# A change to a kernel

A Trainium2 kernel in raw Bass. Each change is traced through the code before it is run; then its result is given, and at the end why.

## The inputs

From the reference program:

~~~python
kernel_name = 'mk_recurrent_d2_jaxref_r8_09d4a2'
~~~

The reference program's inputs, by name, type and shape:

~~~text
L0_attn_x: float32 [1, 1024, 256]
L0_attn_wq: float32 [256, 16, 128]
L0_attn_wk: float32 [256, 16, 128]
L0_attn_wv: float32 [256, 16, 128]
L0_attn_wo: float32 [16, 128, 256]
L0_attn_q_scale: float32 [128]
L0_attn_k_scale: float32 [128]
L0_ffn_router_w: float32 [32, 256]
L0_ffn_e_bias: float32 [32]
L0_ffn_W_gate: float32 [32, 256, 128]
L0_ffn_W_up: float32 [32, 256, 128]
L0_ffn_W_down: float32 [32, 128, 256]
L0_ffn_shared_gate: float32 [256, 256]
L0_ffn_shared_up: float32 [256, 256]
L0_ffn_shared_down: float32 [256, 256]
L1_attn_Wq: float32 [256, 128]
L1_attn_Wk: float32 [256, 128]
L1_attn_Wkg1: float32 [256, 16]
L1_attn_Wkg2: float32 [16, 128]
L1_attn_bkg2: float32 [128]
L1_attn_Wv: float32 [256, 256]
L1_attn_Wg: float32 [256, 256]
L1_attn_bg: float32 [256]
L1_attn_Wo: float32 [256, 256]
L1_attn_ln1_w: float32 [256]
L1_attn_ln2_w: float32 [256]
L1_attn_W1: float32 [256, 704]
L1_attn_W3: float32 [256, 704]
L1_attn_W2: float32 [704, 256]
L1_ffn_router_w: float32 [256, 64]
L1_ffn_router_bias: float32 [64]
L1_ffn_wg: float32 [64, 256, 64]
L1_ffn_wu: float32 [64, 256, 64]
L1_ffn_wd: float32 [64, 64, 256]
L1_ffn_swg: float32 [2, 256, 256]
L1_ffn_swu: float32 [2, 256, 256]
L1_ffn_swd: float32 [2, 256, 256]
~~~

## The kernel

This version passes the check below. Parts that the changes do not touch are left out, as marked.

~~~python
import concourse.bass as bass
import numpy as np
from concourse import mybir
from contextlib import ExitStack
F32 = mybir.dt.float32
F16 = mybir.dt.float16
ALU = mybir.AluOpType
ACT = mybir.ActivationFunctionType
AX = mybir.AxisListType
P = 128
T = 1024
NT = T // P
D = 256
DC = D // P
HALF = 512
LN_EPS = 1e-5
H, HD = 16, 128
RMS_EPS0 = 1e-6
WSCALE = 64.0
E0, NG0, GE0, TKG0, K0, I0 = 32, 8, 4, 3, 4, 128
CAP = int(np.ceil(1.25 * T / E0))
# ... lines 22 to 25 left out
GH, GK, GV = 16, 8, 16
# ... lines 27 to 29 left out
E1, F1, K1 = 64, 64, 4
# ... lines 31 to 33 left out
class Chain:
    def __init__(self, engine, done):
        self.engine, self.done, self.count = engine, done, 0
    def __call__(self, instruction):
        self.count += 1
        instruction.then_inc(self.done, 1)
        self.engine.wait_ge(self.done, self.count)
# ... lines 41 to 45 left out
def identities(nc, env):
    ident, ident16 = env["sb"]("ident", [P, P], F32), env["sb"]("ident16", [P, P], F16)
    env.update(ident=ident, ident16=ident16)
    done = env["sem"]("ident_done")
    with nc.Block() as block:
        @block.gpsimd
        def _(pool):
            chain = Chain(pool, done)
            for m in (ident, ident16):
# ... lines 55 to 57 left out
def band(pool, chain, out, first, pattern, channel_multiplier, width):
    chain(pool.memset(out, 1.0))
    chain(pool.affine_select(out=out, in_=out, compare_op=ALU.is_ge, fill=0.0, base=first, pattern=pattern,
                             channel_multiplier=channel_multiplier))
    chain(pool.affine_select(out=out, in_=out, compare_op=ALU.is_ge, fill=0.0, base=width - 1 - first,
                             pattern=[[-step, n] for step, n in pattern], channel_multiplier=-channel_multiplier))
def mixture_masks(nc, env, sb):
    ones16 = sb("ones16", [P, P], F16)
    upper16 = sb("upper16", [P, P], F16)
    steps = sb("steps", [P, CAP], F32)
    slot_expert = sb("slot_expert", [P, ST, E0], F32)
    env.update(ones16=ones16, upper16=upper16, steps=steps, slot_expert=slot_expert)
    done = env["sem"]("masks_done")
    with nc.Block() as block:
        @block.gpsimd
        def _(pool):
# ... lines 74 to 77 left out
            chain(pool.iota(steps[:, :], [[1, CAP]], base=1, channel_multiplier=0,
                            allow_small_or_imprecise_dtypes=True))
            band(pool, chain, slot_expert[:, :, :], 0, [[P, ST], [-CAP, E0]], 1, CAP)
def head_masks(nc, env, sb):
    spread = sb("spread", [P, GK, P], F16)
    gather_h = sb("gather_h", [P, GK, P], F32)
    env.update(spread=spread, gather_h=gather_h)
    done = env["sem"]("head_masks_done")
    with nc.Block() as block:
        @block.gpsimd
        def _(pool):
# ... lines 89 to 95 stand in the diff
        mv = local.enter_context(nc.sbuf_tensor(tag + "_mv", [P, NT, 2], F32))
        var = local.enter_context(nc.sbuf_tensor(tag + "_var", [P, NT], F32))
        std = local.enter_context(nc.sbuf_tensor(tag + "_std", [P, NT], F32))
        inv = local.enter_context(nc.sbuf_tensor(tag + "_inv", [P, NT], F32))
        stats_done, mv_done, var_ready, std_ready = (sem(tag + s) for s in ("_st", "_mv", "_var", "_std"))
        inv_done, xn_ready, xT_ready, evac_done = (sem(tag + s) for s in ("_inv", "_xn", "_xT", "_ev"))
        with nc.Block() as block:
            @block.vector
            def _(dve):
# ... lines 105 to 116 left out
                for n in range(NT):
                    dve.tensor_scalar(xn[:, n, :], x[:, n, :], mv[:, n, 0:1], inv[:, n:n + 1],
                                      ALU.subtract, ALU.mult).then_inc(xn_ready, 1)
            @block.scalar
            def _(act):
                act.wait_ge(var_ready, 1)
                act.activation(std[:, :], var[:, :], ACT.Sqrt).then_inc(std_ready, 1)
                for n in range(NT):
                    act.wait_ge(xT_ready, n + 1)
                    act.activation(xnT[:, :, n * P:(n + 1) * P],
                                   psum[:, n % 2, 0:D].rearrange("p (c t) -> p c t", c=DC),
                                   ACT.Copy).then_inc(evac_done, 1)
            @block.tensor
            def _(pe):
                for n in range(NT):
                    pe.wait_ge(xn_ready, n + 1)
# ... lines 133 to 140 stand in the diff
    with nc.Block() as block:
        @block.vector
        def _(dve):
            for i, (x, high, low) in enumerate(pairs):
                dve.tensor_copy(high, x).then_inc(done, 1)
                dve.wait_ge(done, i + 1)
                dve.tensor_tensor(low, x, high, ALU.subtract)
def top_k_mask(dve, chain, scores, k, best, named, replaced, mask):
# ... lines 149 to 156 left out
def route0(nc, env, router_w, e_bias):
    sem, psum, ident = env["sem"], env["psum"], env["ident"]
    xnT, ones16, upper16, steps = env["xnT"], env["ones16"], env["upper16"], env["steps"]
    member, wk_h, wk_l = env["member"], env["wk_h"], env["wk_l"]
    with ExitStack() as local:
        def tmp(name, shape, dt=F32):
            return local.enter_context(nc.sbuf_tensor("r0_" + name, shape, dt))
        rw, rwT, bias = tmp("rw", [E0, D]), tmp("rwT", [P, DC, E0]), tmp("bias", [P, E0])
# ... lines 165 to 169 left out
        sel16 = tmp("sel16", [P, NT, E0], F16)
        w, wsum, winv = tmp("w", [P, NT, E0]), tmp("wsum", [P, NT]), tmp("winv", [P, NT])
        keep, place = tmp("keep", [P, NT, E0]), tmp("place", [P, NT, E0])
        loaded = [sem("r0_ld0"), sem("r0_ld1")]
# ... lines 174 to 178 left out
        with nc.Block() as block:
            @block.sync
            def _(sp):
                sp.dma_start(rw[:, :], router_w).then_inc(loaded[0], 16)
                sp.dma_start(bias[:, :], e_bias.partition_broadcast(P)).then_inc(loaded[1], 16)
            @block.tensor
            def _(pe):
                pe.wait_ge(loaded[0], 16)
                for c in range(DC):
                    last = pe.transpose(turned[:, c, :], rw[:, c * P:(c + 1) * P], ident[0:E0, 0:E0])
                last.then_inc(rwT_ready, 1)
                pe.wait_ge(rwT_done, 1)
                for n in range(NT):
                    for c in range(DC):
                        last = pe.matmul(logits[:, n, :], xnT[:, c, n * P:(n + 1) * P], rwT[:, c, :],
# ... lines 194 to 202 left out
            def _(act):
                act.wait_ge(rwT_ready, 1)
                act.activation(rwT[:, :, :], turned, ACT.Copy).then_inc(rwT_done, 1)
# ... lines 206 to 208 left out
            def _(dve):
                chain = Chain(dve, dve_done)
                dve.wait_ge(prob_ready, 1)
                dve.wait_ge(loaded[1], 16)
                chain(dve.tensor_tensor(sc[:, :, :], prob[:, :, :], bcast(bias[:, :], 1, NT), ALU.add))
                pair = sc[:, :, :].rearrange("p n (g a b) -> p (n g) a b", a=2, b=2)
                chain(dve.tensor_tensor(hi2[:, :, :], pair[:, :, :, 0], pair[:, :, :, 1], ALU.max))
                chain(dve.tensor_tensor(lo2[:, :, :], pair[:, :, :, 0], pair[:, :, :, 1], ALU.min))
# ... lines 217 to 240 left out
                chain(dve.tensor_tensor(wk_l[:, :, :], w[:, :, :], wk_h[:, :, :], ALU.subtract))
                for n in range(NT):
                    chain(dve.tensor_tensor(member[:, n, :, :], bcast(place[:, n, :], 2, CAP),
                                            bcast(steps[:, :], 1, E0), ALU.is_equal))
def experts0(nc, env, w_gate, w_up, w_down):
    sem, psum = env["sem"], env["psum"]
# ... lines 247 to 250 left out
    with ExitStack() as local:
        def tmp(name, shape, dt=F32):
            return local.enter_context(nc.sbuf_tensor("e0_" + name, shape, dt))
# ... lines 254 to 257 left out
        with nc.Block() as block:
            @block.tensor
            def _(pe):
                for c in range(DC):
                    for k, (at, size) in enumerate(cuts):
                        bank = c * len(cuts) + k
                        for n in range(NT):
                            slots = member[:, n, :, :].rearrange("p e c -> p (e c)")[:, at:at + size]
# ... lines 266 to 277 left out
            def _(act):
                for c in range(DC):
                    for k, (at, size) in enumerate(cuts):
                        bank = c * len(cuts) + k
                        act.wait_ge(gathered, bank + 1)
                        act.activation(xgT[:, c, at:at + size], psum[:, bank, 0:size], ACT.Copy).then_inc(xg_done, 1)
# ... lines 284 to 290 left out
        wd = [tmp(f"wd{b}", [P, D]) for b in range(2)]
# ... lines 292 to 296 left out
        gu_ready, silu_done, h_ready, y_ready, y_done = (sem("e0_" + s) for s in ("gu", "si", "h", "y", "yd"))
# ... lines 298 to 349 left out
def combine0(nc, env, shared_gate, shared_up, shared_down):
    sem, psum, ident = env["sem"], env["psum"], env["ident"]
    member, yT, w_slot, xnT, gate0 = (env[k] for k in ("member", "yT", "w_slot", "xnT", "gate0"))
    ident16 = env["ident16"]
    IC = IS // P
    with ExitStack() as local:
        def tmp(name, shape, dt=F32):
            return local.enter_context(nc.sbuf_tensor("c0_" + name, shape, dt))
# ... lines 358 to 361 left out
        loaded = [sem(f"c0_ld{i}") for i in range(3)]
        wT_ready, wT_done, gu_ready, silu_done, h_ready = (sem("c0_" + s) for s in ("wT", "wTd", "gu", "si", "h"))
# ... lines 364 to 408 left out
        y_ready, yh_done, yl_done, m_ready, m_done, o_ready, o_done = (
            sem("c1_" + s) for s in ("y", "yh", "yl", "m", "md", "o", "od"))
        mcuts = [(0, 8), (8, ST - 8)]
        with nc.Block() as block:
            @block.tensor
            def _(pe):
# ... lines 415 to 420 left out
                for n in range(NT):
                    slots = member[:, n, :, :].rearrange("p e c -> p (e c)")
                    for k, (at, size) in enumerate(mcuts):
                        step = 2 * n + k
# ... lines 425 to 467 left out
def mixture0(nc, env, w):
    with ExitStack() as local:
        def tmp(name, shape, dt=F32):
            return local.enter_context(nc.sbuf_tensor(name, shape, dt))
# ... lines 472 to 482 left out
def store_tokens(nc, env, tag, out, tile):
    stored = env["sem"](tag + "_stored")
# ... lines 485 to 489 left out
def attention0(nc, env, w):
    sem, psum, ident, ident16 = env["sem"], env["psum"], env["ident"], env["ident16"]
# ... lines 492 to 505 left out
    KT = NT
    PROB = 4096.0
    S_BANK, T_BANK, O_BANK, SIDE_BANKS = 0, 4, 6, (7, 6)
    with ExitStack() as local:
        def tmp(name, shape, dt=F32):
            return local.enter_context(nc.sbuf_tensor("a0_" + name, shape, dt))
        wf = [tmp(f"wf{b}", [P, DC, 3, HD]) for b in range(2)]
        w_h = [tmp(f"wh{b}", [P, DC, 3, HD], F16) for b in range(2)]
        w_l = [tmp(f"wl{b}", [P, DC, 3, HD], F16) for b in range(2)]
# ... lines 515 to 530 left out
        w_loaded = [sem(f"a0_wld{b}") for b in range(2)]
# ... lines 532 to 546 left out
        with nc.Block() as block:
# ... lines 548 to 562 left out
            def _(pool):
# ... lines 564 to 572 left out
                def split_weights(t, b, loads):
# ... lines 574 to 577 left out
                    flat, high = (x.rearrange("p c j d -> p (c j d)") for x in (wf[b][:, :, :, :], w_h[b][:, :, :, :]))
# ... lines 579 to 594 left out
                def split_parts(t, b):
                    later = not isinstance(t, int) or t >= 2
                    kinds = [(i, kind, g) for i, (kind, g) in enumerate(SIDE) if kind != "qk"]
                    for k, (i, kind, g) in enumerate(kinds):
                        pool.wait_ge(side_free, NS * t + i + 1)
                        if kind == "turn":
                            if g == 0 and later:
                                pool.wait_ge(s_ready, QT * (t - 1))
                            at = (slice(None), g // 2, slice((g % 2) * HALF, (g % 2 + 1) * HALF))
                            whole, high, low = qkT_f[at], qkT_h[b][at], qkT_l[b][at]
                        else:
                            if g == 0 and later:
                                pool.wait_ge(pv_ready, 2 * t - 2)
                            whole, high, low = (x[:, 4 * g:4 * g + 4, :].rearrange("p n d -> p (n d)")
# ... lines 609 to 624 left out
            def _(pe):
                def side(t, s, b):
# ... lines 627 to 638 left out
                    else:
# ... lines 640 to 643 left out
                        for k in range(tiles):
                            n = g * tiles + k
                            dst = out[:, k * cols:(k + 1) * cols]
                            for c in range(DC):
                                xh, xl = (x[:, c, n * P:(n + 1) * P] for x in (xT_h, xT_l))
                                wh, wl = (x[b][:, c, j0:j1, :].rearrange("p j d -> p (j d)") for x in (w_h, w_l))
# ... lines 650 to 722 left out
            def _(act):
                def side(t, s, b):
# ... lines 725 to 736 left out
                    elif kind == "turn":
                        j, at = g // 2, (g % 2) * HALF
                        if g == 0 and (later or t > 0):
                            act.wait_ge(qkT_ready, 4 * t)
                        act.activation(qkT_f[:, j, at:at + HALF], bank, ACT.Copy,
                                       scale=qk_scale[:, j:j + 1]).then_inc(side_free, 1)
                    else:
                        if g == 0 and (later or t > 0):
                            act.wait_ge(v_ready, 2 * t)
                        act.activation(v_f[:, 4 * g:4 * g + 4, :].rearrange("p n d -> p (n d)"), bank, ACT.Copy,
                                       scale=1.0 / WSCALE).then_inc(side_free, 1)
# ... lines 748 to 754 left out
                def turned(t, m):
# ... lines 756 to 759 left out
                    src = psum[:, T_BANK:T_BANK + 2, :].rearrange("p a (k q) -> p a k q", k=KT)
# ... lines 761 to 792 left out
            def _(dve):
# ... lines 794 to 819 left out
                def outputs(t, g):
                    dve.wait_ge(o_high, 2 * t + g + 1)
                    at = (slice(None), bass.ds(t, 1), slice(g * HALF, (g + 1) * HALF))
# ... lines 823 to 841 left out
def project0(nc, env, w):
    sem, psum = env["sem"], env["psum"]
    oT_h, oT_l, x, gate0 = (env[k] for k in ("oT_h", "oT_l", "x", "gate0"))
    with ExitStack() as local:
        def tmp(name, shape, dt=F32):
            return local.enter_context(nc.sbuf_tensor("p0_" + name, shape, dt))
        HQ = 4
        wf = [tmp(f"wf{b}", [P, HQ, D]) for b in range(2)]
        wo_h, wo_l = tmp("wo_h", [P, H, D], F16), tmp("wo_l", [P, H, D], F16)
        sg = [tmp(f"sg{b}", [P, D]) for b in range(2)]
        loaded = [sem(f"p0_ld{b}") for b in range(2)]
        wh_ready, w_ready, y_ready, sg_ready, x_ready = (sem("p0_" + s) for s in ("wh", "w", "y", "sg", "x"))
        wo = w["L0_attn_wo"].rearrange("h d e -> d h e")
        with nc.Block() as block:
# ... lines 856 to 862 left out
            def _(act):
                for q in range(H // HQ):
                    act.wait_ge(loaded[q % 2], 16 * (q // 2 + 1))
                    act.activation(wo_h[:, q * HQ:(q + 1) * HQ, :], wf[q % 2][:, :, :], ACT.Copy,
                                   scale=WSCALE).then_inc(wh_ready, 1)
# ... lines 868 to 894 left out
def gated_linear_attention(nc, env, w):
    sem, psum, ident = env["sem"], env["psum"], env["ident"]
    xn, s1 = env["xn"], env["s1"]
    KD = GH * GK
    G1 = 16
    FT = -(-HID // P)
    with ExitStack() as outer:
        def keep(name, shape, dt=F32):
            return outer.enter_context(nc.sbuf_tensor("g1_" + name, shape, dt))
# ... lines 904 to 910 left out
        def rms_turned(tag, source, which, xT):
            ss_done, ms_done, rt_done, inv_done, xr_ready, t_ready, evac = (
# ... lines 913 to 949 left out
        with ExitStack() as local:
            def tmp(name, shape, dt=F32):
                return local.enter_context(nc.sbuf_tensor("g1_" + name, shape, dt))
# ... lines 953 to 958 left out
            loads = [(wq, w["L1_attn_Wq"]), (wk, w["L1_attn_Wk"]), (wg1, w["L1_attn_Wkg1"]), (wv, w["L1_attn_Wv"]),
                     (wg, w["L1_attn_Wg"])]
            w_loaded = [sem(f"g1_wl{i}") for i in range(len(loads) + 3)]
# ... lines 962 to 976 left out
            q_ready, mid_ready, mid_done, z_ready, v_ready, g_ready = (sem("g1_" + s) for s in ("q", "m", "md", "z", "v", "g"))
# ... lines 978 to 1059 left out
            STEPS = 2 * GK
            with nc.Block() as block:
# ... lines 1062 to 1104 left out
                def _(act):
                    for cv in range(2):
                        act.wait_ge(o_step, 8 * (cv + 1))
                        act.activation(oT[:, cv, :], psum[:, 4 + 2 * cv:6 + 2 * cv, :].rearrange("p a b -> p (a b)"),
                                       ACT.Copy).then_inc(oT_done, 1)
            t_ready, o_done = sem("g3_t"), sem("g3_o")
            with nc.Block() as block:
                @block.tensor
                def _(pe):
                    for n in range(NT):
# ... lines 1115 to 1118 left out
                        last.then_inc(t_ready, 1)
                @block.scalar
                def _(act):
                    for n in range(NT):
                        act.wait_ge(t_ready, n + 1)
                        act.activation(o[:, n, :].rearrange("p (h c d) -> p c d h", c=2, d=8),
                                       psum[:, n % 2, 0:D].rearrange("p (c d h) -> p c d h", c=2, d=8), ACT.Copy).then_inc(o_done, 1)
        with ExitStack() as local:
            def tmp(name, shape, dt=F32):
                return local.enter_context(nc.sbuf_tensor("g4_" + name, shape, dt))
# ... lines 1129 to 1132 left out
            wo_loaded, dve_done, sq_done, rt_done, og_ready, t_ready, evac, y_ready, s_done = (
                sem("g4_" + s) for s in ("wl", "d", "sq", "rt", "og", "t", "e", "y", "s"))
            oh = o[:, :, :].rearrange("p n (h d) -> p (n h) d", h=GH)
            with nc.Block() as block:
# ... lines 1137 to 1140 left out
                def _(dve):
# ... lines 1142 to 1144 left out
                    chain(dve.tensor_tensor(oh, oh, bcast(mean[:, :], 2, GV), ALU.subtract))
# ... lines 1146 to 1152 left out
                    for n in range(NT):
                        dve.wait_ge(y_ready, n + 1)
                        dve.tensor_tensor(s1[:, n, :], psum[:, 2 + n % 2, 0:D], xn[:, n, :], ALU.add).then_inc(s_done, 1)
                @block.scalar
                def _(act):
# ... lines 1158 to 1161 left out
                    for n in range(NT):
                        act.wait_ge(t_ready, n + 1)
                        act.activation(ogT[:, :, n * P:(n + 1) * P], psum[:, n % 2, 0:D].rearrange("p (c t) -> p c t", c=DC),
                                       ACT.Copy).then_inc(evac, 1)
                @block.tensor
                def _(pe):
                    pe.wait_ge(og_ready, 1)
                    pe.wait_ge(wo_loaded, 16)
                    for n in range(NT):
                        if n >= 2:
                            pe.wait_ge(evac, n - 1)
                        for c in range(DC):
                            last = pe.transpose(psum[:, n % 2, c * P:(c + 1) * P], o[:, n, c * P:(c + 1) * P], ident[:, :])
                        last.then_inc(t_ready, 1)
                    for n in range(NT):
# ... lines 1177 to 1182 left out
                        last.then_inc(y_ready, 1)
        with ExitStack() as local:
            def tmp(name, shape, dt=F32):
                return local.enter_context(nc.sbuf_tensor("m1_" + name, shape, dt))
# ... lines 1187 to 1192 left out
            loaded = [sem(f"m1_l{i}") for i in range(4)]
            gu_ready, silu_done, h_ready, y_ready, y_done = (sem("m1_" + s) for s in ("gu", "si", "h", "y", "yd"))
            with nc.Block() as block:
                @block.sync
                def _(sp):
                    sp.dma_start(w1[:, :, :], w["L1_attn_W1"].rearrange("(c p) n -> p c n", p=P)).then_inc(loaded[0], 16)
                    sp.dma_start(w3[:, :, :], w["L1_attn_W3"].rearrange("(c p) n -> p c n", p=P)).then_inc(loaded[1], 16)
                    sp.dma_start(w2[:, 0:FT - 1, :], w["L1_attn_W2"][0:(FT - 1) * P, :].rearrange("(f p) n -> p f n", p=P)).then_inc(loaded[2], 16)
                    sp.dma_start(w2[0:REST, FT - 1, :], w["L1_attn_W2"][(FT - 1) * P:HID, :]).then_inc(loaded[3], 16)
                steps = [(f, half) for f in range(FT) for half in range(2)]
                @block.tensor
                def _(pe):
                    pe.wait_ge(loaded[0], 16)
                    pe.wait_ge(loaded[1], 16)
                    for s, (f, half) in enumerate(steps):
                        rows = min(P, HID - f * P)
                        if s >= 2:
                            pe.wait_ge(h_ready, s - 1)
# ... lines 1211 to 1214 left out
                        last.then_inc(gu_ready, 1)
                    pe.wait_ge(h_ready, len(steps))
                    pe.wait_ge(loaded[2], 16)
                    pe.wait_ge(loaded[3], 16)
                    for n in range(NT):
# ... lines 1220 to 1225 left out
                        last.then_inc(y_ready, 1)
                @block.scalar
                def _(act):
                    for s, (f, half) in enumerate(steps):
                        rows = min(P, HID - f * P)
                        act.wait_ge(gu_ready, s + 1)
                        if s >= 2:
                            act.wait_ge(h_ready, s - 1)
                        act.activation(sg[0:rows, s % 2, :], psum[0:rows, 2 * (s % 2), :], ACT.Silu).then_inc(silu_done, 1)
                @block.vector
                def _(dve):
                    for s, (f, half) in enumerate(steps):
                        rows = min(P, HID - f * P)
                        dve.wait_ge(silu_done, s + 1)
                        dve.tensor_tensor(hT[0:rows, f, half * HALF:(half + 1) * HALF], psum[0:rows, 2 * (s % 2) + 1, :],
                                          sg[0:rows, s % 2, :], ALU.mult).then_inc(h_ready, 1)
                    for n in range(NT):
                        dve.wait_ge(y_ready, n + 1)
                        dve.tensor_tensor(s1[:, n, :], s1[:, n, :], psum[:, 4 + n % 4, 0:D], ALU.add).then_inc(y_done, 1)
def route1(nc, env, router_w, router_bias, comb_dram):
    sem, psum, ident, xnT = env["sem"], env["psum"], env["ident"], env["xnT"]
    with ExitStack() as local:
        def tmp(name, shape, dt=F32):
            return local.enter_context(nc.sbuf_tensor("r1_" + name, shape, dt))
        rw, bias = tmp("rw", [P, DC, E1]), tmp("bias", [P, E1])
        es, er, sel = tmp("es", [P, NT, E1 + 8]), tmp("er", [P, NT, E1 + 8]), tmp("sel", [P, NT, E1])
        best, named = tmp("best", [P, NT, 8]), tmp("named", [P, NT, 8])
        shifted, prob, comb = tmp("shifted", [P, NT, E1]), tmp("prob", [P, NT, E1]), tmp("comb", [P, NT, E1])
        top, total = tmp("top", [P, NT]), tmp("total", [P, NT])
        combT = tmp("combT", [E1, T])
        loaded = [sem(f"r1_ld{i}") for i in range(2)]
        logits_ready, dve_done, exp_ready, comb_ready, t_ready, ct_ready, stored = (
            sem("r1_" + s) for s in ("lg", "d", "ex", "cb", "t", "ct", "st"))
        logits = psum[:, 0, :].rearrange("p (n e) -> p n e", n=NT)
# ... lines 1260 to 1266 stand in the diff
                sp.wait_ge(stored, 16)
            @block.tensor
            def _(pe):
                pe.wait_ge(loaded[0], 16)
                for n in range(NT):
                    for c in range(DC):
                        last = pe.matmul(logits[:, n, :], xnT[:, c, n * P:(n + 1) * P], rw[:, c, :],
# ... lines 1274 to 1276 left out
                for n in range(NT):
                    last = pe.transpose(psum[0:E1, 2 + n // 4, (n % 4) * P:(n % 4 + 1) * P], comb[:, n, :], ident[:, :])
                last.then_inc(t_ready, 1)
            @block.scalar
            def _(act):
                act.wait_ge(dve_done, 2)
                act.activation(prob[:, :, :], shifted[:, :, :], ACT.Exp).then_inc(exp_ready, 1)
                act.wait_ge(t_ready, 1)
                act.activation(combT[:, :], psum[0:E1, 2:4, :].rearrange("p a b -> p (a b)"), ACT.Copy).then_inc(ct_ready, 1)
            @block.vector
            def _(dve):
                chain = Chain(dve, dve_done)
                dve.wait_ge(logits_ready, 1)
                dve.wait_ge(loaded[1], 16)
                chain(dve.reduce_max(top[:, :], logits, AX.X))
                chain(dve.tensor_tensor(shifted[:, :, :], logits, bcast(top[:, :], 2, E1), ALU.subtract))
# ... lines 1293 to 1298 left out
                chain(dve.tensor_tensor(prob[:, :, :], prob[:, :, :], bcast(total[:, :], 2, E1), ALU.mult))
                chain(dve.tensor_tensor(prob[:, :, :], prob[:, :, :], sel[:, :, :], ALU.mult))
                chain(dve.reduce_sum(total[:, :], prob[:, :, :], AX.X))
                chain(dve.reciprocal(total[:, :], total[:, :]))
                dve.tensor_tensor(comb[:, :, :], prob[:, :, :], bcast(total[:, :], 2, E1), ALU.mult).then_inc(comb_ready, 1)
def mixture1(nc, env, w, out):
    sem, psum, ident = env["sem"], env["psum"], env["ident"]
# ... lines 1306 to 1312 stand in the diff
        def tmp(name, shape, dt=F32):
# ... lines 1314 to 1322 stand in the diff
        h_h = [tmp(f"hh{b}", [P, HALF], F16) for b in range(4)]
        h_l = [tmp(f"hl{b}", [P, HALF], F16) for b in range(4)]
# ... lines 1325 to 1420 stand in the diff
                        pe.wait_ge(g_ready, n - 1)
                    for c in range(DC):
                        last = pe.transpose(psum[:, 4 + n % 2, c * P:(c + 1) * P], yT[:, c, n * P:(n + 1) * P], ident[:, :])
# ... lines 1424 to 1438 stand in the diff
                    hs = 2 * s + half
                    act.wait_ge(h_ready, hs + 1)
# ... lines 1441 to 1463 stand in the diff
                        last = act.activation(yT[:, c, half * HALF:(half + 1) * HALF], psum[:, 2 * c + half, :], ACT.Copy,
                                              scale=1.0 / WSCALE)
                    last.then_inc(y_ready, 1)
                for n in range(NT):
                    act.wait_ge(t_ready, n + 1)
                    if n >= 2:
                        act.wait_ge(p_ready, n - 1)
                    act.activation(gate1[n % 2][:, :], psum[:, 4 + n % 2, 0:D], ACT.Silu).then_inc(g_ready, 1)
            @block.gpsimd
            def _(pool):
                with pool.Fori(0, PAIRS // 2) as i:
                    for b in range(2):
                        for half in range(2):
                            pool.wait_ge(silu_ready, 2 * (2 * i + b + 2) + half + 1)
                            if half == 0:
                                pool.wait_ge(cb_loaded[b], 32 * i + 32)
                            pool.tensor_tensor(sg[half][:, :], sg[half][:, :], cb[b][:, half * HALF:(half + 1) * HALF],
# ... lines 1481 to 1490 stand in the diff
                        dve.wait_ge(mixed, hs - 3)
                    else:
                        dve.wait_ge(silu_ready, hs + 1)
                    if not (isinstance(s, int) and s == 0):
                        dve.wait_ge(hl_ready, hs - 1)
                    dve.scalar_tensor_tensor(hf[half][:, :], psum[:, 5 + 2 * half, :], 1.0 / WSCALE, sg[half][:, :],
                                             ALU.mult, ALU.mult).then_inc(h_ready, 1)
                def low(s, b, half):
                    hs = 2 * s + half
# ... lines 1500 to 1514 stand in the diff
                    dve.wait_ge(p_ready, n + 1)
                    dve.tensor_tensor(x[:, n, :], x[:, n, :], prod[n % 2][:, :], ALU.add).then_inc(x_ready, 1)
    store_tokens(nc, env, "out", out, x)
def program(nc, w, out):
    with ExitStack() as ctx:
        def sb(name, shape, dt):
            return ctx.enter_context(nc.sbuf_tensor(name, shape, dt))
        in_use = []
        def sem(name):
            in_use.append(nc.alloc_semaphore(name=name))
            return in_use[-1]
        env = {"sem": sem, "sb": sb}
        env["psum"] = ctx.enter_context(nc.psum_tensor("psum", [P, 8, HALF], F32))
# ... lines 1528 to 1534 left out
        with ExitStack() as layer0:
            def tmp(name, shape, dt):
                return layer0.enter_context(nc.sbuf_tensor(name, shape, dt))
            env["gate0"] = tmp("gate0", [P, NT, D], F32)
            env["xT_h"], env["xT_l"] = tmp("xT_h", [P, DC, T], F16), tmp("xT_l", [P, DC, T], F16)
            with ExitStack() as norm:
                env["xn"] = norm.enter_context(nc.sbuf_tensor("xn0", [P, NT, D], F32))
                env["xnT"] = xnT = norm.enter_context(nc.sbuf_tensor("xnT0", [P, DC, T], F32))
                layer_norm(nc, env, "ln0", x, env["xn"], xnT)
                split16(nc, env, "xT0", [(xnT[:, :, :], env["xT_h"][:, :, :], env["xT_l"][:, :, :])])
                mixture0(nc, env, w)
            env["oT_h"], env["oT_l"] = tmp("oT_h", [P, H, T], F16), tmp("oT_l", [P, H, T], F16)
            attention0(nc, env, w)
            project0(nc, env, w)
        nc.clear_and_free_semaphores(in_use)
# ... lines 1550 to 1556 stand in the diff
    + ["L0_ffn_" + k for k in ("router_w", "e_bias", "W_gate", "W_up", "W_down", "shared_gate", "shared_up", "shared_down")] \
    + ["L1_attn_" + k for k in ("Wq", "Wk", "Wkg1", "Wkg2", "bkg2", "Wv", "Wg", "bg", "Wo", "ln1_w", "ln2_w", "W1", "W3", "W2")] \
    + ["L1_ffn_" + k for k in ("router_w", "router_bias", "wg", "wu", "wd", "swg", "swu", "swd")]
def kernel(**inputs):
    import concourse.bacc as bacc
    from concourse.bass_utils import run_bass_kernel_spmd
    nc = bacc.Bacc("TRN2", target_bir_lowering=False, num_devices=1)
    arrays, aps = {}, {}
# ... lines 1565 to 1572 left out
~~~

## The check

Each version is built for the chip and then run in the instruction-level simulator with its race detector on. The run must end, and the outputs must be finite and agree with the reference within bounds. A version can fail by a data race, a semaphore race, a deadlock, NaN or inf, wrong values, a read of memory that it has not written, or a refusal by the build. The simulator fills memory that was never written with NaN and refuses most reads of bytes that still belong to an earlier tile.

## Change 1, to the kernel above

~~~diff
--- before.py
+++ after.py
@@ -89,7 +89,7 @@
             chain = Chain(pool, done)
             band(pool, chain, spread[:, :, :], 0, [[GH * GK, GK], [1, P]], -GK, GK)
             band(pool, chain, gather_h[:, :, :], 0, [[GH * GK, GK], [-GK, P]], 1, GK)
-def layer_norm(nc, env, tag, x, xn, xnT):
+def layer_norm(nc, env, tag, x, xn, xnT, interleaved=False):
     sem, ident, psum = env["sem"], env["ident"], env["psum"]
     with ExitStack() as local:
         stats = local.enter_context(nc.sbuf_tensor(tag + "_stats", [P, NT, 6], F32))
@@ -133,8 +133,8 @@
                     if n >= 2:
                         pe.wait_ge(evac_done, n - 1)
                     for c in range(DC):
-                        last = pe.transpose(psum[:, n % 2, c * P:(c + 1) * P], xn[:, n, c * P:(c + 1) * P],
-                                            ident[:, :])
+                        channels = xn[:, n, c::DC] if interleaved else xn[:, n, c * P:(c + 1) * P]
+                        last = pe.transpose(psum[:, n % 2, c * P:(c + 1) * P], channels, ident[:, :])
                     last.then_inc(xT_ready, 1)
 def split16(nc, env, tag, pairs):
     done = env["sem"](tag + "_high")
@@ -1260,7 +1260,7 @@
         with nc.Block() as block:
             @block.sync
             def _(sp):
-                sp.dma_start(rw[:, :, :], router_w.rearrange("(c p) e -> p c e", p=P)).then_inc(loaded[0], 16)
+                sp.dma_start(rw[:, :, :], router_w.rearrange("(p c) e -> p c e", p=P)).then_inc(loaded[0], 16)
                 sp.dma_start(bias[:, :], router_bias.partition_broadcast(P)).then_inc(loaded[1], 16)
                 sp.wait_ge(ct_ready, 1)
                 sp.dma_start(comb_dram, combT[:, :]).then_inc(stored, 16)
@@ -1306,7 +1306,6 @@
     xnT, x, s1 = env["xnT"], env["x"], env["s1"]
     PAIRS = E1 // 2
     STEPS = PAIRS + SH1 // P
-    NW = 3 * DC
     comb_dram = nc.dram_tensor("comb_by_expert", [E1, T], F32, kind="Internal").ap()
     route1(nc, env, w["L1_ffn_router_w"], w["L1_ffn_router_bias"], comb_dram)
     with ExitStack() as local:
@@ -1314,9 +1313,12 @@
             return local.enter_context(nc.sbuf_tensor("e1_" + name, shape, dt))
         xT_h, xT_l = tmp("xTh", [P, DC, T], F16), tmp("xTl", [P, DC, T], F16)
         split16(nc, env, "e1_x", [(xnT[:, :, :], xT_h[:, :, :], xT_l[:, :, :])])
-        wf = [tmp(f"wf{b}", [P, NW, P]) for b in range(2)]
-        w_h = [tmp(f"wh{b}", [P, NW, P], F16) for b in range(2)]
-        w_l = [tmp(f"wl{b}", [P, NW, P], F16) for b in range(2)]
+        gu_f = [tmp(f"guf{b}", [P, 2, 2, DC, F1]) for b in range(2)]
+        gu_h = [tmp(f"guh{b}", [P, 2, DC, P], F16) for b in range(2)]
+        gu_l = [tmp(f"gul{b}", [P, 2, DC, P], F16) for b in range(2)]
+        dn_f = [tmp(f"dnf{b}", [P, DC, P]) for b in range(2)]
+        dn_h = [tmp(f"dnh{b}", [P, DC, P], F16) for b in range(2)]
+        dn_l = [tmp(f"dnl{b}", [P, DC, P], F16) for b in range(2)]
         cb = [tmp(f"cb{b}", [P, T]) for b in range(2)]
         sg = [tmp(f"sg{b}", [P, HALF]) for b in range(2)]
         hf = [tmp(f"hf{b}", [P, HALF]) for b in range(2)]
@@ -1325,96 +1327,108 @@
         yT = tmp("yT", [P, DC, T])
         gate1 = [tmp(f"gate{b}", [P, D]) for b in range(2)]
         prod = [tmp(f"prod{b}", [P, D]) for b in range(2)]
-        w_loaded = [sem(f"e1_wl{b}") for b in range(2)]
+        gu_loaded = [sem(f"e1_gl{b}") for b in range(2)]
+        dn_loaded = [sem(f"e1_dl{b}") for b in range(2)]
         cb_loaded = [sem(f"e1_cl{b}") for b in range(2)]
-        (wh_ready, w_ready, gu_ready, silu_ready, mixed, h_ready, hh_ready, hl_ready, down_done, y_ready,
-         t_ready, g_ready, p_ready, x_ready, stored) = (sem("e1_" + s) for s in (
-             "wh", "w", "gu", "si", "mi", "h", "hh", "hl", "dn", "y", "t", "g", "p", "x", "st"))
-        LOADS = 5 * 16
+        (guh_ready, gul_ready, dnh_ready, dnl_ready, gu_ready, silu_ready, mixed, h_ready, hh_ready, hl_ready,
+         down_done, y_ready, t_ready, g_ready, p_ready, x_ready) = (sem("e1_" + s) for s in (
+             "gh", "gl", "dh", "dl", "gu", "si", "mi", "h", "hh", "hl", "dn", "y", "t", "g", "p", "x"))
+        GU_LOADS = 2 * 16
         wg, wu, wd = (w["L1_ffn_" + k] for k in ("wg", "wu", "wd"))
         swg, swu, swd = (w["L1_ffn_" + k] for k in ("swg", "swu", "swd"))
-        def steps(engine, step):
-            for s in range(2):
-                step(s, s, False)
-            with engine.Fori(0, PAIRS // 2) as i:
-                for b in range(2):
-                    step(2 * i + 2 + b, b, True)
-            for s in range(STEPS - 2, STEPS):
-                step(s, s % 2, False)
         with nc.Block() as block:
             @block.sync
             def _(sp):
-                def load_shared(q, b):
+                def load_shared_gate_up(q, b):
                     e, at = q // 2, (q % 2) * P
                     for j, src in enumerate((swg, swu)):
-                        for c in range(DC):
-                            sp.dma_start(wf[b][:, DC * j + c, :], src[e, c * P:(c + 1) * P, at:at + P]).then_inc(w_loaded[b], 16)
-                    sp.dma_start(wf[b][:, 2 * DC:, :].rearrange("p c d -> p (c d)"), swd[e, at:at + P, :]).then_inc(w_loaded[b], 16)
-                def load_routed(pair, b):
+                        sp.dma_start(gu_f[b][:, j, :, :, :].rearrange("p e c f -> p (e c f)").rearrange("p (c f) -> p c f", c=DC),
+                                     src[e, :, at:at + P].rearrange("(p c) f -> p c f", p=P)).then_inc(gu_loaded[b], 16)
+                def load_shared_down(q, b):
+                    e, at = q // 2, (q % 2) * P
+                    sp.dma_start(dn_f[b][:, :, :].rearrange("p c d -> p (c d)"), swd[e, at:at + P, :]).then_inc(dn_loaded[b], 16)
+                def load_gate_up(pair, b):
                     for j, src in enumerate((wg, wu)):
-                        for c in range(DC):
-                            sp.dma_start(wf[b][:, DC * j + c, :].rearrange("p (e f) -> p e f", e=2),
-                                         src[bass.ds(2 * pair, 2), c * P:(c + 1) * P, :].rearrange("e p f -> p e f"))\
-                              .then_inc(w_loaded[b], 16)
-                    sp.dma_start(wf[b][:, 2 * DC:, :].rearrange("p c d -> p (c d)"),
-                                 wd[bass.ds(2 * pair, 2), :, :].rearrange("e f d -> (e f) d")).then_inc(w_loaded[b], 16)
+                        sp.dma_start(gu_f[b][:, j, :, :, :].rearrange("p e c f -> p e (c f)"),
+                                     src[bass.ds(2 * pair, 2), :, :].rearrange("e (p c) f -> p e (c f)", p=P))\
+                          .then_inc(gu_loaded[b], 16)
+                def load_down(pair, b):
+                    sp.dma_start(dn_f[b][:, :, :].rearrange("p c d -> p (c d)"),
+                                 wd[bass.ds(2 * pair, 2), :, :].rearrange("e f d -> (e f) d")).then_inc(dn_loaded[b], 16)
                 def load_comb(pair, b):
                     for e in range(2):
                         sp.dma_start(cb[b][e * F1:(e + 1) * F1, :],
                                      comb_dram[bass.ds(2 * pair + e, 1), :].rearrange("o t -> (o t)").partition_broadcast(F1))\
                           .then_inc(cb_loaded[b], 16)
                 for b in range(2):
-                    load_shared(b, b)
+                    load_shared_gate_up(b, b)
+                    load_shared_down(b, b)
+                for b in range(2):
                     load_comb(b, b)
                 for b in range(2):
-                    sp.wait_ge(w_ready, b + 1)
-                    load_routed(b, b)
+                    sp.wait_ge(gul_ready, b + 1)
+                    load_gate_up(b, b)
+                    sp.wait_ge(dnl_ready, b + 1)
+                    load_down(b, b)
                 with sp.Fori(0, PAIRS // 2 - 1) as i:
                     for b in range(2):
-                        sp.wait_ge(w_ready, 2 * i + b + 3)
-                        load_routed(2 * i + b + 2, b)
                         sp.wait_ge(mixed, 2 * (2 * i + b) + 2)
                         load_comb(2 * i + b + 2, b)
+                        sp.wait_ge(gul_ready, 2 * i + b + 3)
+                        load_gate_up(2 * i + b + 2, b)
+                        sp.wait_ge(dnl_ready, 2 * i + b + 3)
+                        load_down(2 * i + b + 2, b)
                 for b in range(2):
-                    sp.wait_ge(w_ready, PAIRS + b + 1)
-                    load_shared(2 + b, b)
+                    sp.wait_ge(gul_ready, PAIRS + b + 1)
+                    load_shared_gate_up(2 + b, b)
+                    sp.wait_ge(dnl_ready, PAIRS + b + 1)
+                    load_shared_down(2 + b, b)
             @block.tensor
             def _(pe):
                 def gate_up(s, b, half):
                     hs = 2 * s + half
                     if half == 0:
-                        pe.wait_ge(w_ready, s + 1)
-                    if not (isinstance(s, int) and hs < 2):
+                        pe.wait_ge(gul_ready, s + 1)
+                    if not (isinstance(s, int) and s == 0):
                         pe.wait_ge(h_ready, hs - 1)
                     cols = slice(half * HALF, (half + 1) * HALF)
                     for j in range(2):
                         out = psum[:, 4 + 2 * half + j, :]
                         for c in range(DC):
-                            wh, wl = w_h[b][:, DC * j + c, :], w_l[b][:, DC * j + c, :]
+                            wh, wl = gu_h[b][:, j, c, :], gu_l[b][:, j, c, :]
                             pe.matmul(out, wh, xT_h[:, c, cols], start=(c == 0), stop=False)
                             pe.matmul(out, wh, xT_l[:, c, cols], start=False, stop=False)
                             last = pe.matmul(out, wl, xT_h[:, c, cols], start=False, stop=(c == DC - 1))
                     last.then_inc(gu_ready, 1)
                 def down(s, b, half, first=False, end=False):
                     hs = 2 * s + half
+                    if half == 0:
+                        pe.wait_ge(dnl_ready, s + 1)
                     pe.wait_ge(hl_ready, hs + 1)
                     hh, hl = h_h[2 * b + half][:, :], h_l[2 * b + half][:, :]
                     for c in range(DC):
                         out = psum[:, 2 * c + half, :]
-                        wh, wl = w_h[b][:, 2 * DC + c, :], w_l[b][:, 2 * DC + c, :]
+                        wh, wl = dn_h[b][:, c, :], dn_l[b][:, c, :]
                         pe.matmul(out, wh, hh, start=first, stop=False)
                         pe.matmul(out, wh, hl, start=False, stop=False)
                         last = pe.matmul(out, wl, hh, start=False, stop=end)
                     last.then_inc(down_done, 1)
-                def step(s, b, routed):
-                    first = isinstance(s, int) and s == 0
+                gate_up(0, 0, 0)
+                gate_up(0, 0, 1)
+                for half in range(2):
+                    gate_up(1, 1, half)
+                    down(0, 0, half, first=True)
+                with pe.Fori(0, PAIRS // 2) as i:
+                    for b in range(2):
+                        for half in range(2):
+                            gate_up(2 * i + 2 + b, b, half)
+                            down(2 * i + 1 + b, 1 - b, half)
+                for s in range(STEPS - 2, STEPS):
                     for half in range(2):
-                        gate_up(s, b, half)
-                        if not first:
-                            down(s - 1, 1 - b, half, isinstance(s, int) and s == 1)
-                steps(pe, step)
+                        gate_up(s, s % 2, half)
+                        down(s - 1, (s - 1) % 2, half)
                 for half in range(2):
-                    down(STEPS - 1, (STEPS - 1) % 2, half, False, True)
+                    down(STEPS - 1, (STEPS - 1) % 2, half, end=True)
                 for n in range(NT):
                     pe.wait_ge(y_ready, n // 4 + 1)
                     if n >= 2:
@@ -1424,15 +1438,27 @@
                     last.then_inc(t_ready, 1)
             @block.scalar
             def _(act):
-                def split_high(s, b, loads):
-                    act.wait_ge(w_loaded[b], LOADS * loads)
+                def gate_up_high(s, b, loads, routed):
+                    act.wait_ge(gu_loaded[b], GU_LOADS * loads)
+                    if not (isinstance(s, int) and s < 2):
+                        act.wait_ge(gu_ready, 2 * s - 2)
+                    if routed:
+                        for j in range(2):
+                            last = act.activation(gu_h[b][:, j, :, :].rearrange("p c (e f) -> p e c f", e=2), gu_f[b][:, j, :, :, :],
+                                                  ACT.Copy, scale=WSCALE)
+                    else:
+                        last = act.activation(gu_h[b][:, :, :, :].rearrange("p j c n -> p (j c n)"),
+                                              gu_f[b][:, :, :, :, :].rearrange("p j e c f -> p (j e c f)"), ACT.Copy, scale=WSCALE)
+                    last.then_inc(guh_ready, 1)
+                def down_high(s, b, loads):
+                    act.wait_ge(dn_loaded[b], 16 * loads)
                     if not (isinstance(s, int) and s < 2):
                         act.wait_ge(down_done, 2 * s - 2)
-                    act.activation(w_h[b][:, :, :], wf[b][:, :, :], ACT.Copy, scale=WSCALE).then_inc(wh_ready, 1)
-                def silu(s, b, half, routed):
+                    act.activation(dn_h[b][:, :, :], dn_f[b][:, :, :], ACT.Copy, scale=WSCALE).then_inc(dnh_ready, 1)
+                def silu(s, b, half):
                     hs = 2 * s + half
                     act.wait_ge(gu_ready, hs + 1)
-                    if not (isinstance(s, int) and hs < 2):
+                    if not (isinstance(s, int) and s == 0):
                         act.wait_ge(h_ready, hs - 1)
                     act.activation(sg[half][:, :], psum[:, 4 + 2 * half, :], ACT.Silu, scale=1.0 / WSCALE).then_inc(silu_ready, 1)
                 def high(s, b, half):
@@ -1441,23 +1467,28 @@
                     if not (isinstance(s, int) and s < 2):
                         act.wait_ge(down_done, hs - 3)
                     act.activation(h_h[2 * b + half][:, :], hf[half][:, :], ACT.Copy).then_inc(hh_ready, 1)
-                split_high(0, 0, 1)
-                split_high(1, 1, 1)
-                for s in range(2):
-                    for half in range(2):
-                        silu(s, s, half, False)
-                        high(s, s, half)
-                    split_high(s + 2, s, 2)
-                with act.Fori(0, PAIRS // 2) as i:
-                    for b in range(2):
-                        for half in range(2):
-                            silu(2 * i + 2 + b, b, half, True)
-                            high(2 * i + 2 + b, b, half)
-                        split_high(2 * i + 4 + b, b, i + 3)
-                for s in range(STEPS - 2, STEPS):
-                    for half in range(2):
-                        silu(s, s % 2, half, False)
-                        high(s, s % 2, half)
+                def step(s, b, gate_up=None, down=None):
+                    silu(s, b, 0)
+                    high(s, b, 0)
+                    silu(s, b, 1)
+                    if gate_up is not None:
+                        gate_up_high(s + 2, b, *gate_up)
+                    high(s, b, 1)
+                    if down is not None:
+                        down_high(s + 1, 1 - b, down)
+                gate_up_high(0, 0, 1, False)
+                down_high(0, 0, 1)
+                gate_up_high(1, 1, 1, False)
+                step(0, 0, (2, True), 1)
+                step(1, 1, (2, True), 2)
+                with act.Fori(0, PAIRS // 2 - 1) as i:
+                    step(2 * i + 2, 0, (i + 3, True), i + 2)
+                    step(2 * i + 3, 1, (i + 3, True), i + 3)
+                LAST = PAIRS // 2 + 2
+                step(STEPS - 4, 0, (LAST, False), LAST - 1)
+                step(STEPS - 3, 1, (LAST, False), LAST)
+                step(STEPS - 2, 0, None, LAST)
+                step(STEPS - 1, 1)
                 act.wait_ge(down_done, 2 * STEPS)
                 for half in range(2):
                     for c in range(DC):
@@ -1481,10 +1512,22 @@
                                                ALU.mult).then_inc(mixed, 1)
             @block.vector
             def _(dve):
-                def split_low(s, b):
-                    dve.wait_ge(wh_ready, s + 1)
-                    dve.scalar_tensor_tensor(w_l[b][:, :, :], wf[b][:, :, :], WSCALE, w_h[b][:, :, :],
-                                             ALU.mult, ALU.subtract).then_inc(w_ready, 1)
+                def gate_up_low(s, b, routed):
+                    dve.wait_ge(guh_ready, s + 1)
+                    if routed:
+                        for j in range(2):
+                            order = "p c (e f) -> p e c f"
+                            last = dve.scalar_tensor_tensor(gu_l[b][:, j, :, :].rearrange(order, e=2), gu_f[b][:, j, :, :, :], WSCALE,
+                                                            gu_h[b][:, j, :, :].rearrange(order, e=2), ALU.mult, ALU.subtract)
+                    else:
+                        last = dve.scalar_tensor_tensor(gu_l[b][:, :, :, :].rearrange("p j c n -> p (j c n)"),
+                                                        gu_f[b][:, :, :, :, :].rearrange("p j e c f -> p (j e c f)"), WSCALE,
+                                                        gu_h[b][:, :, :, :].rearrange("p j c n -> p (j c n)"), ALU.mult, ALU.subtract)
+                    last.then_inc(gul_ready, 1)
+                def down_low(s, b):
+                    dve.wait_ge(dnh_ready, s + 1)
+                    dve.scalar_tensor_tensor(dn_l[b][:, :, :], dn_f[b][:, :, :], WSCALE, dn_h[b][:, :, :],
+                                             ALU.mult, ALU.subtract).then_inc(dnl_ready, 1)
                 def hidden(s, b, half, routed):
                     hs = 2 * s + half
                     if routed:
@@ -1500,15 +1543,27 @@
                     dve.wait_ge(hh_ready, hs + 1)
                     dve.tensor_tensor(h_l[2 * b + half][:, :], hf[half][:, :], h_h[2 * b + half][:, :],
                                       ALU.subtract).then_inc(hl_ready, 1)
-                split_low(0, 0)
-                split_low(1, 1)
-                def step(s, b, routed):
-                    for half in range(2):
-                        hidden(s, b, half, routed)
-                        low(s, b, half)
-                    if not isinstance(s, int) or s < STEPS - 2:
-                        split_low(s + 2, b)
-                steps(dve, step)
+                def step(s, b, routed, gate_up=None, down=True):
+                    hidden(s, b, 0, routed)
+                    low(s, b, 0)
+                    if gate_up is not None:
+                        gate_up_low(s + 2, b, gate_up)
+                    hidden(s, b, 1, routed)
+                    low(s, b, 1)
+                    if down is not None:
+                        down_low(s + 1, 1 - b)
+                gate_up_low(0, 0, False)
+                down_low(0, 0)
+                gate_up_low(1, 1, False)
+                step(0, 0, False, True)
+                step(1, 1, False, True)
+                with dve.Fori(0, PAIRS // 2 - 1) as i:
+                    step(2 * i + 2, 0, True, True)
+                    step(2 * i + 3, 1, True, True)
+                step(STEPS - 4, 0, True, False)
+                step(STEPS - 3, 1, True, False)
+                step(STEPS - 2, 0, False)
+                step(STEPS - 1, 1, False, down=False)
                 for n in range(NT):
                     dve.wait_ge(g_ready, n + 1)
                     dve.tensor_tensor(prod[n % 2][:, :], gate1[n % 2][:, :], s1[:, n, :], ALU.mult).then_inc(p_ready, 1)
@@ -1550,7 +1605,7 @@
         nc.all_engine_barrier()
         env["xn"], env["xnT"] = sb("xn1", [P, NT, D], F32), sb("xnT1", [P, DC, T], F32)
         env["s1"] = sb("s1", [P, NT, D], F32)
-        layer_norm(nc, env, "ln1", x, env["xn"], env["xnT"])
+        layer_norm(nc, env, "ln1", x, env["xn"], env["xnT"], interleaved=True)
         gated_linear_attention(nc, env, w)
         mixture1(nc, env, w, out)
 _INS = ["L0_attn_x"] + ["L0_attn_" + k for k in ("wq", "wk", "wv", "wo", "q_scale", "k_scale")] \
~~~

### Trace

1. The hunks in order.
 - `layer_norm` gains `interleaved`; the transpose reads `xn[:, n, c::DC]` into `psum[:, n % 2, ...]`.
 - `route1` loads `rw` as `"(p c) e -> p c e"`.
 - `mixture1` drops `NW`; `wf/w_h/w_l` become `gu_f/gu_h/gu_l` and `dn_f/dn_h/dn_l`.
 - Semaphore `w_loaded` splits into `gu_loaded`, `dn_loaded`; `wh_ready`, `w_ready` split into `guh/gul/dnh/dnl_ready`; `stored` goes; `steps()` goes.
 - SP: separate gate/up and down loads with new waits.
 - PE: `gate_up` waits on `gul_ready`, `down` on `dnl_ready`; the loop is written out.
 - ACT: `gate_up_high`, `down_high` and a new `step`.
 - DVE: `gate_up_low`, `down_low` and a new `step`.
 - `program` passes `interleaved=True` for `ln1`.

2. Channel order. With DC = 2, `xn[:, n, c::DC]` takes channels c, c+2, ..., so `xnT[p, c, t]` holds channel 2p+c. `rw` by `(p c)` puts row 2p+c at `[p, c]`. `src[...].rearrange("e (p c) f -> p e (c f)")` and the shared `(p c) f -> p c f` give the same row. The shared gate/up columns are then read from `gu_f` flat as (c, 128), matching `gu_h[b][:, j, c, :]` flat. The routed copy maps `p e c f` onto `p c (e f)`, so `gu_h[:, j, c, e*64+f]` is right. Any other reader of `xnT` inside the attention lies on left-out lines; `gated_linear_attention` binds `xn, s1` in what is printed. The orders agree.

3. Space. `gu_f` has 2·2·2·64 = 512 elements and `dn_f` 256, together 768 = 6·128, the old `NW*P`. The f16 pairs match likewise. No growth.

4. Operands. The routed ACT copy has free dims e, c, f with sizes 2, 2, 64, and the DVE `scalar_tensor_tensor` has the same three free dims, all in SBUF, partitions from dim 0. The Trainium skill's SBUF page gives an operand a start address and 4-D step/count pairs; partition plus three fits that layout. The f16 outputs go to SBUF, so the PSUM write rule does not apply. The DMA sides end in contiguous runs and do not cast.

5. Does reuse of `gu_h[b]` race PE? `act.wait_ge(gu_ready, 2 * s - 2)`: for s = 2 the value is 2, both halves of step 0; for s = 35 it is 68, steps 0 to 33. That covers the last reader of the slot. `gul` is written behind `guh_ready >= s+1`, so it inherits the wait. For `dn_h`, `down_done >= 2s-2` is the same count. Two ACT or DVE instructions with one increment on the last: the Trainium skill calls these queues strict FIFO, but that is not itself completion; the two parts of each pair write disjoint j, and the increment sits on the later. That leaves the first part's completion resting on the in-order pipe, a small residual.

6. Does the load overwrite a staging buffer in use? `sp.wait_ge(gul_ready, b + 1)` precedes `load_gate_up(b, b)`: slot 0 after step 0's low, slot 1 after step 1's. In the loop, trip i = 0, b = 0 waits 3, step 2's low, then loads pair 2, step 4. Trip 14, b = 1 waits 32 and loads pair 31, step 33. After it, the waits are 33 and 34 for shared steps 34 and 35. The down side uses the same numbers. Both producers, high and low, are behind the low's increment.

7. Load counts. `GU_LOADS` = 32 per fill. Slot 0 fills: shared 1, sixteen routed, shared 1 = 18. `LAST = PAIRS // 2 + 2` = 18, used by `step(STEPS - 4, 0, (LAST, False), LAST - 1)`. For i = 0, `(i + 3, True)` requests step 4, fill 3 of slot 0. Down at i = 0: step 3, slot 1, `i + 2` = 2, the second fill; step 4, slot 0, `i + 3` = 3. The counts fit.

8. Could startup stall? SP waits `dnl_ready >= 2`, from `down_low(1, 1)` at the end of DVE step 0. ACT's `down_high(1, 1, 1)` comes after `gate_up_high(2, 0, 2, True)`, which needs `load_gate_up(0, 0)`; SP issued that after `gul_ready >= 1` and before this wait. DVE's `gate_up_low(2)` needs `guh_ready >= 3`, supplied there. PE `down(0, ...)` needs `dnl_ready >= 1`, given before the steps. The start runs on.

9. Middle trip. SP waits `mixed >= 2*(2i+b)+2`, both halves of step 2i+b+2. ACT issues `silu(s, b, 1)` before `gate_up_high(s + 2, ...)`, so the Pool product does not depend on the load SP has yet to issue. No cycle.

10. Now the down splits at the tail. STEPS is 36: two shared steps, 32 pairs, shared q = 2 and 3. ACT calls of `down_high`: one for s = 0 up front, steps 0 and 1 give s = 1, 2; fifteen trips give s = 3 to 32; step 32 gives 33, step 33 gives 34, step 34 (`step(STEPS - 2, 0, None, LAST)`) gives 35. `step(STEPS - 1, 1)` leaves `down=None`, so none. `dnh_ready` ends at 36.

11. DVE: `def step(s, b, routed, gate_up=None, down=True)` with the test `if down is not None:`. The last call is `step(STEPS - 1, 1, False, down=False)`. Is the last `down_low` skipped? `False is not None` is true, so it is not. The call is `down_low(36, 0)`, that is `dve.wait_ge(dnh_ready, 37)`.

12. Who can bring `dnh_ready` to 37? Only `down_high` increments it, 36 times by step 10. The wait stands before DVE's token loop, so `p_ready` is never raised; ACT stops at `act.wait_ge(p_ready, n - 1)` for n = 2, and the final `x` additions never run. No other engine can release it.

13. Forecast. The final DVE wait for 37 against 36 increments is unconditional on every schedule. The strided routed operands and the single increment on pairs are only possible concerns and nothing printed makes them fail earlier. The version is expected to hang at the end of the expert loop.

Verdict before the run: it deadlocks (chance of passing: 3 in 100).

### Result

The version was refused by the build.

~~~text
AssertionError: scalar_tensor_tensor: in1 lowers to [[512, 128], [64, 2], [128, 2], [1, 64]], which has 3 free dimensions of more than one element; the compiler back end takes at most two besides the partition dimension (contiguous dimensions merge: slice or rearrange the operand so that they do, or issue one scalar_tensor_tensor per outer index) (the compiler back end: "ScalarTensorTensor instruction requires 2D or 3D inputs")
  line 1513, in mixture1: @block.vector
  line 1558, in _: step(0, 0, False, True)
  line 1550, in step: gate_up_low(s + 2, b, gate_up)
  line 1520, in gate_up_low: last = dve.scalar_tensor_tensor(gu_l[b][:, j, :, :].rearrange(order, e=2), gu_f[b][:, j, :, :, :], WSCALE,
~~~

## Trying a fix

The message refuses `in1`, the operand `gu_h[b][:, j, :, :].rearrange(order, e=2)` in `gate_up_low`. Its row is 2·2·128 = 512 elements; e steps 64, c steps 128, f steps 1, so neither outer pair merges and three free dimensions remain where two are allowed. The output `gu_l` has the same pattern; `gu_f` is contiguous. Change 1 brought in this rearrangement, and step 4 accepted it. A repair must keep the channel order with two free dimensions per operand: one instruction per e does that, leaving the staging layout and loads alone. Behind it stands the fault of steps 10 to 12: `down=False` passes `is not None`, so `down_low(36, 0)` waits for 37 against 36 increments. The last call needs `down=None`.

~~~diff
--- before.py
+++ after.py
@@ -1517,7 +1517,8 @@
                     if routed:
                         for j in range(2):
-                            order = "p c (e f) -> p e c f"
-                            last = dve.scalar_tensor_tensor(gu_l[b][:, j, :, :].rearrange(order, e=2), gu_f[b][:, j, :, :, :], WSCALE,
-                                                            gu_h[b][:, j, :, :].rearrange(order, e=2), ALU.mult, ALU.subtract)
+                            for e in range(2):
+                                cols = slice(e * F1, (e + 1) * F1)
+                                last = dve.scalar_tensor_tensor(gu_l[b][:, j, :, cols], gu_f[b][:, j, e, :, :], WSCALE,
+                                                                gu_h[b][:, j, :, cols], ALU.mult, ALU.subtract)
                     else:
                         last = dve.scalar_tensor_tensor(gu_l[b][:, :, :, :].rearrange("p j c n -> p (j c n)"),
@@ -1564,5 +1565,5 @@
                 step(STEPS - 3, 1, True, False)
                 step(STEPS - 2, 0, False)
-                step(STEPS - 1, 1, False, down=False)
+                step(STEPS - 1, 1, False, down=None)
                 for n in range(NT):
                     dve.wait_ge(g_ready, n + 1)
~~~

Each operand now has free dimensions c and f only, and four instructions cover every (j, e) once. `gul_ready` still rises once per step, on the last of the four. With `down=None`, DVE calls `down_low` for steps 0 to 35, matching the 36 increments. The remaining risks are the single increment behind four instructions, an unseen reader of the reordered `xnT`, and a build limit on the routed ACT copy. These weigh little against the two cured faults. Chance of passing: 84 in 100.

The patched version passed the check.

The run confirms that the two edits together pass the check; the patched version was not run on a chip. No run tested the `down=None` edit alone, so the hang stays a finding from the printed counts. The value 36 for `STEPS` needs `SH1`, which stands on a left-out line; the printed step calls of ACT and DVE, 2 + 30 + 4, agree with it. The patch cures the refused shape and adds no wait. It keeps the channel order and the separate loads, and gives up one instruction per `j` for one per `j` and `e`.

## Why change 1 failed

The rule comes from the message: this instruction takes at most two free dimensions of more than one element besides the partitions, counted after contiguous neighbours merge. It holds for each call, so a split over an outer index satisfies it. Before the change, `split_low` passed `w_l[b][:, :, :]`, `wf[b][:, :, :]` and `w_h[b][:, :, :]` whole, and each merged into one run. The shared branch of `gate_up_low` keeps that protection by flattening its operands, so the first call, `gate_up_low(0, 0, False)`, was not refused.

On a chip. The build refuses this version, so no program exists and nothing reaches a chip.

The trace in hindsight. Step 4 went wrong. It counted "the same three free dims", then closed the operand with "partition plus three fits that layout". That took the general 4-D operand encoding as the limit of every instruction; `scalar_tensor_tensor` has a tighter one. It also missed that `gu_f` merges while the two `order` views do not, which could be worked out from the printed tile shapes. The ACT copy with a similar view drew no refusal, so the limit does not hold for every instruction.

Steps 10 to 12 recount correctly. The hang they find is in the refused code and was not run, since the build stopped first. Step 13 went wrong as well: it set the strided routed operands aside as "only possible concerns" and forecast the hang, but the build refused the version at those operands first.

To carry over. When a change feeds a permuted or sliced view to `scalar_tensor_tensor`, write each operand's step and count pairs, merge only contiguous neighbours, and check that at most two free dimensions of more than one element remain. A view that an ACT `activation` accepts does not settle it for this instruction.
